# Flamingo block, attention phase: rescheduling of the next batch's context-turn and key-projection pieces across TensorE, ScalarE and VectorE

A Trainium2 kernel in raw Bass, reviewed for correctness before it was run.

## The reference

~~~python
import numpy as np
import jax
import jax.numpy as jnp
def _softmax(x, axis=-1):
    return jax.nn.softmax(x, axis=axis)
def _gelu(x):
    return jax.nn.gelu(x, approximate=True)
def _silu(x):
    return jax.nn.silu(x)
def _sigmoid(x):
    return jax.nn.sigmoid(x)
def _layernorm(x, axis=-1, eps=1e-05):
    m = jnp.mean(x, axis=axis, keepdims=True)
    v = jnp.var(x, axis=axis, keepdims=True)
    return (x - m) / jnp.sqrt(v + eps)
def _scatter_add(tgt, idx, src, axis=0):
    return tgt.at[idx].add(src)
def _segment_sum(src, seg, n):
    return jax.ops.segment_sum(src, seg, n)
kernel_name = 'mk_flamingo_gated_d1_seqx_r4_484079'
def setup_inputs(seed: int=0):
    np.random.seed(seed)
    _w = jnp.asarray
    def _rec_inputs():
        import jax
        import jax.numpy as jnp
        _rk = jax.random.key(seed)
        x = -0.0002928 + 1 * jax.random.normal(jax.random.fold_in(_rk, 1), (16, 112, 256), jnp.float32)
        _lenS = 112 - jax.random.randint(jax.random.fold_in(_rk, 7), (16,), 0, max(1, 112 // 4) + 1, jnp.int32)
        _lenS2 = 375 - jax.random.randint(jax.random.fold_in(_rk, 8), (16,), 0, max(1, 375 // 4) + 1, jnp.int32)
        _ctx_1024P = jax.random.normal(jax.random.fold_in(_rk, 11), (16, 16, 256), jnp.float32)
        _ctx_1024c = jax.random.dirichlet(jax.random.fold_in(_rk, 511), 0.3 * jnp.ones((16,), jnp.float32), (16, 375))
        _ctx_1024t = jnp.einsum('bsk,bkd->bsd', _ctx_1024c, _ctx_1024P)
        _ctx_1024t = _ctx_1024t * jax.lax.rsqrt(jnp.mean(jnp.square(_ctx_1024t)) + 1e-12) * 0.953939
        ctx_1024 = -1.39393e-06 + 0.999914 * (_ctx_1024t + 0.3 * jax.random.normal(jax.random.fold_in(_rk, 611), (16, 375, 256), jnp.float32))
        fside_BxSxS2_0 = jax.random.uniform(jax.random.fold_in(_rk, 12), (16, 112, 375), jnp.float32, 0.0, 1)
        _validS = jnp.arange(112)[None, :] < _lenS[:, None]
        _validS2 = jnp.arange(375)[None, :] < _lenS2[:, None]
        _causal = jnp.tril(jnp.ones((112, 112), dtype=bool))
        mask_BxSxS2_ik1 = jnp.where(jnp.broadcast_to(_validS2[:, None, :], (16, 112, 375)), 1, 0).astype(jnp.int32)
        _g = jax.random.normal(jax.random.fold_in(_rk, 9001), (2, 1), jnp.float32)
        _g = jnp.sign(_g) * jnp.maximum(jnp.abs(_g), 1.0) + (_g == 0) * 1.0
        g_xattn = _g[0]
        g_ffn = _g[1]
        return (x, ctx_1024, fside_BxSxS2_0, mask_BxSxS2_ik1, g_xattn, g_ffn)
    x, ctx_1024, fside_BxSxS2_0, mask_BxSxS2_ik1, g_xattn, g_ffn = _rec_inputs()
    def _L0_xattn_setup():
        import jax, jax.numpy as jnp
        import numpy as np
        NUM_HEADS = 16
        HIDDEN = 256
        B, S = (2, 512)
        def _split_heads(x, H):
            b, s, d = x.shape
            return x.reshape(b, s, H, d // H).transpose(0, 2, 1, 3)
        key = jax.random.key(seed)
        ks = jax.random.split(key, 14)
        D = HIDDEN
        scale = 1.0 / np.sqrt(D)
        inp = {'query': jax.random.normal(ks[0], (B, S, D), jnp.float32), 'key_in': jax.random.normal(ks[1], (B, S, D), jnp.float32), 'value': jax.random.normal(ks[2], (B, S, D), jnp.float32), 'group_prob': jax.random.uniform(ks[3], (B, S, S), jnp.float32), 'mask': jax.random.randint(ks[4], (B, S, S), 0, 2, jnp.int32), 'wq_k': jax.random.normal(ks[5], (D, D), jnp.float32) * scale, 'wq_b': jnp.zeros((D,), jnp.float32), 'wk_k': jax.random.normal(ks[6], (D, D), jnp.float32) * scale, 'wk_b': jnp.zeros((D,), jnp.float32), 'wv_k': jax.random.normal(ks[7], (D, D), jnp.float32) * scale, 'wv_b': jnp.zeros((D,), jnp.float32), 'wo_k': jax.random.normal(ks[8], (D, D), jnp.float32) * scale, 'wo_b': jnp.zeros((D,), jnp.float32)}
        return inp
    _L0_xattn_all = _L0_xattn_setup()
    _L0_xattn_in = {k: v for k, v in _L0_xattn_all.items() if k in ('wq_k', 'wq_b', 'wk_k', 'wk_b', 'wv_k', 'wv_b', 'wo_k', 'wo_b')}
    del _L0_xattn_all
    def _L0_ffn_setup():
        import jax, jax.numpy as jnp
        import numpy as np
        D, H, O, E, TOPK = (256, 1024, 256, 8, 2)
        B, S = (4, 256)
        key = jax.random.key(seed)
        ks = jax.random.split(key, 12)
        std = 0.02
        return {'hidden_states': jax.random.normal(ks[0], (B, S, D), dtype=jnp.float32), 'norm_weight': jnp.ones((D,), dtype=jnp.float32), 'router_w': jax.random.normal(ks[1], (E, D), dtype=jnp.float32) * std, 'sw1': jax.random.normal(ks[2], (D, H), dtype=jnp.float32) * (1.0 / np.sqrt(D)), 'sb1': jnp.zeros((H,), dtype=jnp.float32), 'sw2': jax.random.normal(ks[3], (H, O), dtype=jnp.float32) * (1.0 / np.sqrt(H)), 'sb2': jnp.zeros((O,), dtype=jnp.float32), 'ew1': jax.random.normal(ks[4], (E, D, H), dtype=jnp.float32) * (1.0 / np.sqrt(D)), 'eb1': jnp.zeros((E, H), dtype=jnp.float32), 'ew2': jax.random.normal(ks[5], (E, H, O), dtype=jnp.float32) * (1.0 / np.sqrt(H)), 'eb2': jnp.zeros((E, O), dtype=jnp.float32)}
    _L0_ffn_all = _L0_ffn_setup()
    _L0_ffn_in = {k: v for k, v in _L0_ffn_all.items() if k in ('norm_weight', 'router_w', 'sw1', 'sb1', 'sw2', 'sb2', 'ew1', 'eb1', 'ew2', 'eb2')}
    del _L0_ffn_all
    return {'x': x, 'ctx_1024': ctx_1024, 'fside_BxSxS2_0': fside_BxSxS2_0, 'mask_BxSxS2_ik1': mask_BxSxS2_ik1, 'g_xattn': g_xattn, 'g_ffn': g_ffn, 'L0_xattn_wq_k': _L0_xattn_in['wq_k'], 'L0_xattn_wq_b': _L0_xattn_in['wq_b'], 'L0_xattn_wk_k': _L0_xattn_in['wk_k'], 'L0_xattn_wk_b': _L0_xattn_in['wk_b'], 'L0_xattn_wv_k': _L0_xattn_in['wv_k'], 'L0_xattn_wv_b': _L0_xattn_in['wv_b'], 'L0_xattn_wo_k': _L0_xattn_in['wo_k'], 'L0_xattn_wo_b': _L0_xattn_in['wo_b'], 'L0_ffn_norm_weight': _L0_ffn_in['norm_weight'], 'L0_ffn_router_w': _L0_ffn_in['router_w'], 'L0_ffn_sw1': _L0_ffn_in['sw1'], 'L0_ffn_sb1': _L0_ffn_in['sb1'], 'L0_ffn_sw2': _L0_ffn_in['sw2'], 'L0_ffn_sb2': _L0_ffn_in['sb2'], 'L0_ffn_ew1': _L0_ffn_in['ew1'], 'L0_ffn_eb1': _L0_ffn_in['eb1'], 'L0_ffn_ew2': _L0_ffn_in['ew2'], 'L0_ffn_eb2': _L0_ffn_in['eb2']}
def reference(x, ctx_1024, fside_BxSxS2_0, mask_BxSxS2_ik1, g_xattn, g_ffn, L0_xattn_wq_k, L0_xattn_wq_b, L0_xattn_wk_k, L0_xattn_wk_b, L0_xattn_wv_k, L0_xattn_wv_b, L0_xattn_wo_k, L0_xattn_wo_b, L0_ffn_norm_weight, L0_ffn_router_w, L0_ffn_sw1, L0_ffn_sb1, L0_ffn_sw2, L0_ffn_sb2, L0_ffn_ew1, L0_ffn_eb1, L0_ffn_ew2, L0_ffn_eb2):
    import jax
    import jax.numpy as jnp
    def _L0_xattn_ref(query, key_in, value, group_prob, mask, wq_k, wq_b, wk_k, wk_b, wv_k, wv_b, wo_k, wo_b):
        import jax, jax.numpy as jnp
        import numpy as np
        NUM_HEADS = 16
        HIDDEN = 256
        B, S = (2, 512)
        def _split_heads(x, H):
            b, s, d = x.shape
            return x.reshape(b, s, H, d // H).transpose(0, 2, 1, 3)
        H = NUM_HEADS
        dh = query.shape[-1] // H
        q = _split_heads(query @ wq_k + wq_b, H)
        k = _split_heads(key_in @ wk_k + wk_b, H)
        v = _split_heads(value @ wv_k + wv_b, H)
        logits = jnp.einsum('bhqd,bhkd->bhqk', q, k) / jnp.sqrt(jnp.asarray(dh, q.dtype))
        neg = (1.0 - mask.astype(q.dtype)) * -1000000000.0
        logits = logits + neg[:, None, :, :]
        attn = jax.nn.softmax(logits, axis=-1)
        attn = attn * group_prob[:, None, :, :]
        out = jnp.einsum('bhqk,bhkd->bhqd', attn, v)
        out = out.transpose(0, 2, 1, 3).reshape(query.shape[0], -1, H * dh)
        return out @ wo_k + wo_b
    def _L0_ffn_ref(hidden_states, norm_weight, router_w, sw1, sb1, sw2, sb2, ew1, eb1, ew2, eb2):
        import jax, jax.numpy as jnp
        import numpy as np
        D, H, O, E, TOPK = (256, 1024, 256, 8, 2)
        B, S = (4, 256)
        b, s, d = hidden_states.shape
        var = jnp.mean(jnp.square(hidden_states), axis=-1, keepdims=True)
        normed = hidden_states * jax.lax.rsqrt(var + 1e-08) * norm_weight
        shared = jnp.maximum(normed @ sw1 + sb1, 0.0) @ sw2 + sb2
        flat = normed.reshape(-1, d)
        T = flat.shape[0]
        probs = jax.nn.sigmoid(flat @ router_w.T)
        scores, idx = jax.lax.top_k(probs, TOPK)
        w = scores / (jnp.sum(scores, axis=-1, keepdims=True) + 1e-06)
        comb = jnp.zeros((T, E), dtype=flat.dtype)
        comb = comb.at[jnp.arange(T)[:, None], idx].add(w)
        h = jnp.maximum(jnp.einsum('td,edh->teh', flat, ew1) + eb1[None, :, :], 0.0)
        eo = jnp.einsum('teh,eho->teo', h, ew2) + eb2[None, :, :]
        routed = jnp.einsum('teo,te->to', eo, comb)
        return shared + routed.reshape(b, s, -1)
    x = x + jnp.tanh(g_xattn[0]) * _L0_xattn_ref(_layernorm(x, axis=-1), ctx_1024, ctx_1024, fside_BxSxS2_0, mask_BxSxS2_ik1, L0_xattn_wq_k, L0_xattn_wq_b, L0_xattn_wk_k, L0_xattn_wk_b, L0_xattn_wv_k, L0_xattn_wv_b, L0_xattn_wo_k, L0_xattn_wo_b)
    x = x + jnp.tanh(g_ffn[0]) * _L0_ffn_ref(_layernorm(x, axis=-1), L0_ffn_norm_weight, L0_ffn_router_w, L0_ffn_sw1, L0_ffn_sb1, L0_ffn_sw2, L0_ffn_sb2, L0_ffn_ew1, L0_ffn_eb1, L0_ffn_ew2, L0_ffn_eb2)
    return x
_drawn_inputs = setup_inputs
def setup_inputs(seed=0):
    import zlib
    import numpy as np
    out = dict(_drawn_inputs(seed))
    spreads = {'L0_xattn_wq_b': (0.0, 0.1),
     'L0_xattn_wk_b': (0.0, 0.1),
     'L0_xattn_wv_b': (0.0, 0.1),
     'L0_xattn_wo_b': (0.0, 0.1),
     'L0_ffn_norm_weight': (1.0, 0.2),
     'L0_ffn_sb1': (0.0, 0.1),
     'L0_ffn_sb2': (0.0, 0.1),
     'L0_ffn_eb1': (0.0, 0.1),
     'L0_ffn_eb2': (0.0, 0.1)}
    factors = {}
    for name, (base, spread) in spreads.items():
        noise = np.random.default_rng([zlib.crc32(name.encode()), seed]).standard_normal(out[name].shape)
        drawn = base * np.exp(spread * noise) if base else spread * noise
        out[name] = jnp.asarray(drawn.astype(out[name].dtype))
    for name, factor in factors.items():
        out[name] = (out[name] * factor).astype(out[name].dtype)
    return out
~~~

## The kernel before

This version passed the check below.

Parts that the change does not touch are left out, as marked.

~~~python
from contextlib import ExitStack
import concourse.bass as bass
from concourse import mybir
F32, F16, I32 = mybir.dt.float32, mybir.dt.float16, mybir.dt.int32
ALU = mybir.AluOpType
ACT = mybir.ActivationFunctionType
AX = mybir.AxisListType
P = 128
B, S, D = 16, 112, 256
S2, H = 375, 16
DH = D // H
T = B * S
NT = T // P
NTP = 8
KC = 3
KP = S2 // KC
ND = D // P
E, F = 8, 1024
NF = F // P
TILE = 256
ST = T // TILE
RT = (2 * T + E * (TILE - 1)) // TILE
ZT = -(-(RT + 2) // (B - 2))
ROWS = ZT * (B - 2) * TILE
assert ROWS >= (RT + 2) * TILE
RW = 2 * D + 4
YPAD = 4
YROWS = YPAD + 2 * T
SMALLS = 9
PROBS = 8
PREP = 4
BIAS_TILES = 2
LEAD = 3
ZEROS = B - 2
QB = 4
QC = B // QB
Q_TILES = [range(-(-c * QB * S // P), -(-(c + 1) * QB * S // P)) for c in range(QC)]
W_ORDER = (1, 0, 2, 3)
HI, LO = 0, 1
PASSES = ((HI, HI), (HI, LO), (LO, HI))
ORDER = [h + d for h in range(0, H, 4) for d in (0, 2, 1, 3)]
SLOT = 64
STACK = 3 * DH
Q_PARTS, K_PARTS = (HI, LO, HI), (HI, HI, LO)
BACK = 2
LN_EPS, RMS_EPS = 1e-5, 1e-8
BIG = 3.0e38
def flamingo_block(nc, x, ctx, gp, mask, g_xattn, g_ffn, wq, bq, wk, bk, wv, bv, wo, bo, nw, router,
# ... lines 49 to 51 left out
    k_scratch = nc.dram_tensor("k_scratch", (B, H, STACK, S2), F16, kind="Internal").ap()
    q_scratch = nc.dram_tensor("q_scratch", (H, STACK, T), F16, kind="Internal").ap()
    x_sent = nc.dram_tensor("x_sent", (ROWS, RW), F16, kind="Internal").ap()
    y_back = nc.dram_tensor("y_back", (YROWS, D), F32, kind="Internal").ap()
    with ExitStack() as st:
        def sb(name, shape, dt):
            return st.enter_context(nc.sbuf_tensor(name, shape, dt))
        def sem(name):
            return st.enter_context(nc.semaphore(name))
# ... lines 61 to 134 left out
        PAD = 2 * DH
# ... lines 136 to 138 left out
        NX = 2 * ND * F // 2 // D
        y_sb = sb("y_sb", [P, TILE // P, D], F32)
        zero = y_sb[:, :, :].rearrange("p a d -> p (a d)").bitcast(F16)
        ps = st.enter_context(nc.psum_tensor("ps", [P, 8, 512], F32))
        SC, PT, OB, PR = (0, 1), (2, 3), (4, 5), (6, 7)
# ... lines 144 to 185 left out
        SC_FREE, PROBS_FREE, PT_FREE, AT_FREE, O_FREE, Y_FREE = 2, PROBS, 2, 2, 2, 1
        def bank(n, rows, cols):
            return ps[0:rows, n, 0:cols]
        POOL_HEADS = (0, 4, 8, 12)
        NPOOL, NDVE = len(POOL_HEADS), H - len(POOL_HEADS)
# ... lines 191 to 467 left out
        def _(act):
# ... lines 469 to 475 left out
                                   ACT.Copy).then_inc(xn_hi, 1)
            def queries_high(c):
                for m in range(ND):
                    act.wait_ge(q_mm, ND * c + m + 1)
                    act.activation(qT[:, HI, m, c * QB * S:(c + 1) * QB * S], bank(OB[m], P, QB * S), ACT.Identity,
                                   bias=bcol[:, m:m + 1]).then_inc(q_hi, 1)
            def prep_piece(b, k, p):
                act.wait_ge(prep_mm, 7 * b + k + 1)
                if k < 2:
                    act.activation(ctxT[:, :, k].rearrange("p a (c n) -> p a c n", c=KC), turned_ctx(k)[:, :, :, 0:KP],
                                   ACT.Copy).then_inc(prep_act, 1)
                elif k < 4:
                    if not (isinstance(b, int) and b == 0):
                        act.wait_ge(k_out, 96 * b)
                    act.activation(kT[:, HI, k - 2], bank(PR[k - 2], P, S2), ACT.Identity,
                                   bias=bcol[:, k:k + 1]).then_inc(prep_act, 1)
                elif k == 6:
                    act.activation(gpT[:, p], bank(PR[1], KP, KC * S).rearrange("p (c q) -> p c q", c=KC), ACT.Copy).then_inc(prep_act, 1)
                elif k == 4:
                    if isinstance(b, int) and b == 0:
                        act.wait_ge(pad_zero, 2)
                    act.activation(head_columns(p, 0, 2), bank(PR[1], KP, 2 * D).rearrange("p (c h d) -> p c h d", c=2, h=H),
                                   ACT.Copy).then_inc(prep_act, 1)
                else:
                    act.activation(head_columns(p, 2, 3), bank(PR[0], KP, D).rearrange("p (c h d) -> p c h d", c=1, h=H),
                                   ACT.Copy).then_inc(prep_act, 1)
            def head_columns(p, first, end):
                return values_pad[p][:, first:end, 0:H * PAD].rearrange("p c (h e) -> p c h e", h=H)[:, :, :, DH:PAD]
            def take_sums(t, p):
                act.wait_ge(rT_mm, t + 1)
                act.wait_ge(o_read, t + O_FREE)
                act.activation(rT[:, :, :], turned_sums(p), ACT.Copy).then_inc(rT_made, 1)
            def split_out(t):
                act.wait_ge(o_read, t + 1 + O_FREE)
                act.activation(oT[:, HI, :, bass.ds(t * S, S)], o32[:, :, :], ACT.Copy).then_inc(oT_hi, 1)
            weights_high(W_ORDER[0])
            act.wait_ge(small_T, 1)
            act.activation(bcol[:, 0:2], bank(PR[0], P, 4)[:, 0:2], ACT.Copy, scale=0.25).then_inc(small_out, 1)
            act.activation(bcol[:, 2:4], bank(PR[0], P, 4)[:, 2:4], ACT.Copy).then_inc(small_out, 1)
            weights_high(W_ORDER[1])
            act.wait_ge(dve_ask, 1)
            act.activation(nrm[:, 1], nrm[:, 0], ACT.Sqrt).then_inc(act_gave, 1)
            for k in range(4):
                prep_piece(0, k, 0)
            turned_high(Q_TILES[0])
            turned_high(Q_TILES[1])
            queries_high(0)
            weights_high(W_ORDER[2])
            weights_high(W_ORDER[3])
            act.wait_ge(in_small, 16 * SMALLS)
            act.activation(bv_pair[:, HI], bv_in[:, :], ACT.Copy).then_inc(w_hi, 1)
            for c in range(1, QC):
                if c + 1 < QC:
                    turned_high(Q_TILES[c + 1])
                queries_high(c)
            for k in range(4, 7):
                prep_piece(0, k, 0)
            act.wait_ge(small_T, 3)
            act.activation(b1[:, :, :], bank(PT[0], P, NF * (E + 1)).rearrange("p (f e) -> p f e", f=NF), ACT.Copy).then_inc(small_out, 1)
            act.activation(routerT[:, HI], bank(PT[1], P, ND * E).rearrange("p (c e) -> p c e", c=ND), ACT.Copy).then_inc(small_out, 1)
            act.activation(gates[:, :], gates[:, :], ACT.Tanh).then_inc(act_gave, 1)
            def copy_probs(t, n):
                act.wait_ge(pt_made, 16 * t + n + 1 + PROBS_FREE)
                act.wait_ge(av_made, 8 * t + n // 2 - 1 + AT_FREE)
                act.activation(probsT[:, n % 4], bank(PT[n % 2], KP, KC * S).rearrange("p (c q) -> p c q", c=KC), ACT.Copy).then_inc(pt_copied, 1)
            pieces = {0: 1, 3: 2, 5: 3, 11: 4, 13: 5, 14: 6}
            def step(t, p, first=False, t_next=True, t_after=True):
                act.wait_ge(rr_made, t + 1)
                for n in range(H):
                    act.wait_ge(sc_read, 16 * t + n + 1 + SC_FREE)
                    act.activation(probs[:, n % PROBS], probs[:, n % PROBS], ACT.Exp, bias=negmax[:, p, n:n + 1], scale=-1.0,
                                   accum_out=rowsum[:, p, ORDER[n]:ORDER[n] + 1]).then_inc(exp_made, 1)
                    if n - LEAD + 1 in POOL_HEADS:
                        copy_probs(t, n - LEAD + 1)
                    if t_next and n in pieces:
                        prep_piece(t + 1, pieces[n], 1 - p)
                    if t_after and n == H - 1:
                        prep_piece(t + 2, 0, p)
                    if n == 6 and not first:
                        take_sums(t - 1, 1 - p)
                    if n == 10 and not first:
                        split_out(t - 1)
            prep_piece(1, 0, 1)
            step(0, 0, first=True)
            with act.Fori(0, B // 2 - 2) as i:
                step(2 * i + 1, 1)
                step(2 * i + 2, 0)
            step(B - 3, 1)
            step(B - 2, 0, t_after=False)
            step(B - 1, 1, t_next=False, t_after=False)
            take_sums(B - 1, 1)
            split_out(B - 1)
            act.wait_ge(in_w1, 16)
            act.activation(w1[:, 0, HI], w1s[:, :, :], ACT.Copy).then_inc(w1_hi, 1)
            act.wait_ge(in_w2, 16)
            act.activation(w2[:, 0, HI], w2s[:, :, :], ACT.Copy).then_inc(w2_hi, 1)
            act.wait_ge(dve_ask, 2)
            act.activation(nrm[:, 1], nrm[:, 0], ACT.Sqrt).then_inc(act_gave, 1)
            def turned(i):
                act.wait_ge(n2_T, i + 1)
                act.activation(x2T[:, :, :, i * P:(i + 1) * P].rearrange("p a c t -> p (a c) t"),
                               ps[:, i % 4, 0:D].bitcast(F16).rearrange("p (c t) -> p c t", t=P), ACT.Copy).then_inc(n2_Ts, 1)
            act.wait_ge(root_made, 1)
            for i in range(NT):
                act.wait_ge(n2_made, i + 1)
                act.activation(xpair[:, i, 0:D], xn2[:, i], ACT.Copy, scale=nrm[:, 2, i:i + 1]).then_inc(n2_hi, 1)
                if i >= 2:
                    turned(i - 2)
            turned(NT - 2)
            turned(NT - 1)
            def split_high(n, p):
                act.wait_ge(in_w1, 16 * n + 16)
                act.activation(w1[:, p, HI], w1s[:, :, :], ACT.Copy).then_inc(w1_hi, 1)
            def activate(i, e):
                for f in range(NF):
                    act.wait_ge(h_mm, NF * i + (f | 1) + 1)
                    act.activation(hid32[:, f], ps[:, f // 2 % 4, f % 2 * TILE:(f % 2 + 1) * TILE], ACT.Relu,
                                   bias=b1[:, f, e:e + 1]).then_inc(h_relu, 1)
            def take_tile(r):
                act.wait_ge(xT_mm, r + 1)
                act.activation(xT[:, :, :], ps[:, 6, 0:2 * TILE].bitcast(F16).rearrange("p (c t) -> p c t", c=2 * ND),
                               ACT.Copy).then_inc(xT_made, 1)
            def load_tile(r):
                act.dma_start(xin[:, :, :], x_sent[bass.ds(r * TILE, TILE)].rearrange("(a p) c -> p a c", p=P)).then_inc(x_in, 16)
            activate(0, E)
            split_high(1, 1)
            with act.Fori(1, ST) as i:
                activate(i, E)
            act.wait_ge(dve_ask, 3)
            act.activation(top[:, 6:8], top[:, 6:8], ACT.Exp, scale=-1.0).then_inc(act_gave, 1)
            take_tile(0)
            act.wait_ge(words_taken, 1)
            load_tile(1)
            act.wait_ge(tiles_made, 1)
            for e in range(E):
                first = act.value_load(tile_of[0:1, e:e + 1], min_val=e, max_val=RT)
                end = act.value_load(tile_of[0:1, e + 1:e + 2], min_val=e + 1, max_val=RT)
                if e + 1 < E:
                    split_high(e + 2, e % 2)
                with act.Fori(first, end) as r:
                    activate(r + ST, e)
                    take_tile(r + 1)
                    taken = act.compute_val(r + 2)
                    act.wait_ge(consts, 3)
                    act.wait_ge(words_taken, taken)
                    load_tile(r + 2)
            loaded = act.compute_val(end * 16 + 32)
            act.wait_ge(consts, 3)
            act.wait_ge(x_in, loaded)
        @block.tensor
        def _(pe):
# ... lines 627 to 630 left out
                for i in tiles:
                    pe.wait_ge(xn_made, i + 1)
                    if i >= 4:
                        pe.wait_ge(xn_lo, i - 3)
                    for c in range(ND):
                        mm = pe.transpose(ps[:, i % 4, c * P:(c + 1) * P], xn[:, i % NX, c * P:(c + 1) * P], ident[:, :])
                    mm.then_inc(xn_T, 1)
            def queries(c):
                pe.wait_ge(w_lo, 2)
                pe.wait_ge(xn_hi, Q_TILES[c].stop)
                pe.wait_ge(xn_lo, Q_TILES[c].stop)
                for m in range(ND):
                    if c > 0:
                        pe.wait_ge(q_lo, ND * (c - 1) + m + 1)
                    parts = [(w, a, k) for k in range(ND) for w, a in PASSES]
                    for j, (w, a, k) in enumerate(parts):
                        mm = pe.matmul(bank(OB[m], P, QB * S), wpair[:, 0, w, k, m * P:(m + 1) * P],
                                       xnT[:, a, k, c * QB * S:(c + 1) * QB * S], start=(j == 0), stop=(j == len(parts) - 1))
                    mm.then_inc(q_mm, 1)
            def turn_ctx(b, k):
                if k == 0:
                    pe.wait_ge(ctx_lo, b + 1)
                    if isinstance(b, int) and b == 0:
                        pe.wait_ge(small_out, 2)
                    else:
                        pe.wait_ge(prep_act, 7 * b - 1)
                elif not (isinstance(b, int) and b == 0):
                    pe.wait_ge(prep_act, 7 * b)
                for a in range(2):
                    for c in range(KC):
                        mm = pe.transpose(turned_ctx(k)[:, a, c, 0:KP], ctx_pair[:, a, c, k * P:(k + 1) * P], ident16[0:KP, 0:KP])
                mm.then_inc(prep_mm, 1)
            def keys(b, m, part):
                if part == 0:
                    pe.wait_ge(prep_act, 7 * b + 2)
                    if isinstance(b, int) and b == 0 and m == 0:
                        pe.wait_ge(w_lo, 1)
                for j, (w, a) in enumerate(PASSES):
                    mm = pe.matmul(bank(PR[m], P, S2), wpair[:, 1, w, part, m * P:(m + 1) * P], ctxT[:, a, part],
                                   start=(part == 0 and j == 0), stop=(part == 1 and j == 2))
                if part == 1:
                    mm.then_inc(prep_mm, 1)
            def turn_gp(b, p, n):
                pe.wait_ge(in_gp[p], 16 * n)
                pe.wait_ge(prep_act, 7 * b + 5)
                for c in range(KC):
                    mm = pe.transpose(ps[0:KP, PR[1], c * S:(c + 1) * S], gp_in[:, p, c * KP:(c + 1) * KP], ident[0:S, 0:S])
                mm.then_inc(prep_mm, 1)
            def vals(b, c, part):
                if c == 0 and part == 0:
                    pe.wait_ge(prep_lo, 2 * b + 2)
                    if isinstance(b, int) and b == 0:
                        pe.wait_ge(w_lo, 5)
                        pe.wait_ge(consts, 4)
                to = ps[0:KP, PR[0] if c == 2 else PR[1], c % 2 * D:c % 2 * D + D]
                if part == 0:
                    for a in range(2):
                        pe.matmul(to, ones16[0:1, 0:KP], bv_pair[0:1, a], start=(a == 0), stop=False)
                for j, (a, w) in enumerate(PASSES):
                    mm = pe.matmul(to, ctxT[:, a, part, c * KP:(c + 1) * KP], wpair[:, 2, w, part], start=False, stop=(part == 1 and j == 2))
                if part == 1 and c > 0:
                    mm.then_inc(prep_mm, 1)
            def prep_slot(b, n, p, loads):
                if n < 2:
                    turn_ctx(b, n)
                elif 3 <= n < 7:
                    keys(b, (n - 3) // 2, (n - 3) % 2)
                elif 9 <= n < 15:
                    vals(b, (n - 9) // 2, (n - 9) % 2)
                elif n == 15:
                    turn_gp(b, p, loads)
            def turn_sums(t, p):
                pe.wait_ge(rr_made, t + 1 + O_FREE)
                for c in range(ND):
                    mm = pe.transpose(turned_sums(p)[:, c], rrow[:, c * H // ND:(c + 1) * H // ND].rearrange("q h d -> q (h d)"),
                                      ident[0:S, 0:S])
                mm.then_inc(rT_mm, 1)
            def scores(t, n, p, loaded=None):
                h = ORDER[n]
                if n % (H // ND) == 0:
                    pe.wait_ge(k_in[p][n // (H // ND)], loaded)
                    pe.wait_ge(qb_made, 2 * t + 1 + n // (H // ND))
                pe.wait_ge(sc_read, 16 * t + n + 1)
                rows = slice(h % 2 * SLOT, h % 2 * SLOT + STACK)
                pe.matmul(bank(SC[n % 2], S, S2), qb[rows, p, h // 2], kst[rows, p, h // 2], start=True, stop=True).then_inc(sc_made, 1)
            def turn_probs(t, n):
                if n in POOL_HEADS:
                    pe.wait_ge(gp_times, NPOOL * t + by_pool(n))
                else:
                    pe.wait_ge(exp_made, 16 * t + n + 1)
                if n - 2 in POOL_HEADS:
                    pe.wait_ge(pt_copied, NPOOL * t + by_pool(n - 2))
                else:
                    pe.wait_ge(pt_read, NDVE * t + by_dve(n - 2) + PT_FREE)
                for c in range(KC):
                    mm = pe.transpose(ps[0:KP, PT[n % 2], c * S:(c + 1) * S], probs[:, n % PROBS, c * KP:(c + 1) * KP], ident[0:S, 0:S])
                mm.then_inc(pt_made, 1)
            def values(t, n, p):
                if n == 0:
                    pe.wait_ge(o_read, t + 1)
                    pe.wait_ge(prep_act, 7 * t + 7)
                pe.wait_ge(pt_read, NDVE * t + by_dve(n + 1) + PT_FREE)
                if n in POOL_HEADS or n + 1 in POOL_HEADS:
                    pe.wait_ge(pt_copied, NPOOL * t + by_pool(n + 1))
                for c in range(KC):
                    for k in (n, n + 1):
                        h = ORDER[k]
                        half, row = h // (H // ND), h % (H // ND) // 2 * PAD
                        first = h * PAD + (DH if h % 2 == 0 else 0)
                        mm = pe.matmul(ps[row:row + PAD, OB[p], half * S:(half + 1) * S], values_pad[p][:, c, first:first + PAD],
                                       probsT[:, k % 4, c], start=(h % 2 == 0 and c == 0), stop=(h % 2 == 1 and c == KC - 1))
                mm.then_inc(av_made, 1)
            pe.sem_inc(pt_made, PROBS_FREE)
            pe.sem_inc(av_made, AT_FREE)
            for n in range(7):
                prep_slot(0, n, 0, 1)
            turn_x(Q_TILES[0])
            for c in range(QC):
                if c + 1 < QC:
                    turn_x(Q_TILES[c + 1])
                queries(c)
            for n in range(7, H):
                prep_slot(0, n, 0, 1)
            pe.wait_ge(in_small, 16 * SMALLS)
            pe.wait_ge(xn_lo, NT)
            for f in range(NF):
                mm = pe.transpose(ps[:, PT[0], f * (E + 1):(f + 1) * (E + 1)], b1_in[:, f * P:(f + 1) * P], ident[0:E + 1, 0:E + 1])
            mm.then_inc(small_T, 1)
            for c in range(ND):
                mm = pe.transpose(ps[:, PT[1], c * E:(c + 1) * E], r_in[:, c * P:(c + 1) * P], ident[0:E, 0:E])
            mm.then_inc(small_T, 1)
            for n in range(LEAD + 1):
                scores(0, n, 0, 32)
            for n in range(PREP):
                prep_slot(1, n, 1, 1)
            def step(t, p, loads, loaded, loaded_next, first=False, t_next=True, t_after=True):
                for n in range(H):
                    turn_probs(t, n)
                    ahead = n + LEAD + 1
                    if ahead < H:
                        scores(t, ahead, p, loaded)
                    elif t_next:
                        scores(t + 1, ahead - H, 1 - p, loaded_next)
                    if n % 2 == 0:
                        if n > 0:
                            values(t, n - 2, p)
                        elif not first:
                            values(t - 1, H - 2, 1 - p)
                    if n == 3 and not first:
                        turn_sums(t - 1, 1 - p)
                    if n + PREP < H and t_next:
                        prep_slot(t + 1, n + PREP, 1 - p, loads)
                    if n + PREP >= H and t_after:
                        prep_slot(t + 2, n + PREP - H, p, None)
            pe.wait_ge(small_out, 4)
            pe.wait_ge(w_lo, 6)
            step(0, 0, 1, 32, 32, first=True)
            with pe.Fori(0, B // 2 - 2) as i:
                step(2 * i + 1, 1, i + 2, i * 32 + 32, i * 32 + 64)
                step(2 * i + 2, 0, i + 2, i * 32 + 64, i * 32 + 64)
            step(B - 3, 1, B // 2, 32 * B // 2 - 32, 32 * B // 2)
            step(B - 2, 0, B // 2, 32 * B // 2, 32 * B // 2, t_after=False)
            step(B - 1, 1, None, 32 * B // 2, None, t_next=False, t_after=False)
            values(B - 1, H - 2, 1)
            turn_sums(B - 1, 1)
            pe.wait_ge(oT_hi, B)
            pe.wait_ge(oT_lo, B)
            for i in range(NT):
                if i >= 2:
                    pe.wait_ge(x2_made, i - 1)
                parts = [(a, w, k) for k in range(ND) for a, w in PASSES]
                for j, (a, w, k) in enumerate(parts):
                    mm = pe.matmul(bank(OB[i % 2], P, D), oT[:, a, k, i * P:(i + 1) * P], wpair[:, 3, w, k],
                                   start=(j == 0), stop=(j == len(parts) - 1))
                mm.then_inc(pj_mm, 1)
            def route(i):
                pe.wait_ge(n2_Ts, i + 1)
                parts = [(a, w, k) for k in range(ND) for a in range(2) for w in range(2)]
                for j, (a, w, k) in enumerate(parts):
                    mm = pe.matmul(ps[:, PR[1], P + i * E:P + (i + 1) * E], x2T[:, a, k, i * P:(i + 1) * P], routerT[:, w, k],
                                   start=(j == 0), stop=(j == len(parts) - 1))
                mm.then_inc(rl_mm, 1)
            for i in range(NT):
                pe.wait_ge(n2_hi, i + 1)
                pe.wait_ge(n2_lo, i + 1)
                if i >= 4:
                    pe.wait_ge(n2_Ts, i - 3)
                for c in range(2 * ND):
                    mm = pe.transpose(ps[:, i % 4, 0:D].bitcast(F16)[:, c * P:(c + 1) * P], xpair[:, i, c * P:(c + 1) * P], ident16[:, :])
                mm.then_inc(n2_T, 1)
                if i >= 3:
                    route(i - 3)
            for i in range(NT - 3, NT):
                route(i)
            def turn_tile(r):
                pe.wait_ge(x_in, 16 * r + 16)
                for a in range(TILE // P):
                    for c in range(2 * ND):
                        mm = pe.transpose(ps[:, 6, 0:2 * TILE].bitcast(F16)[:, c * TILE + a * P:c * TILE + (a + 1) * P],
                                          xin[:, a, c * P:(c + 1) * P], ident16[:, :])
# ... lines 831 to 881 left out
        def _(dve):
# ... lines 883 to 920 left out
            def queries_low(c):
                for m in range(ND):
                    dve.wait_ge(q_hi, ND * c + m + 1)
                    cols = slice(c * QB * S, (c + 1) * QB * S)
                    dve.scalar_tensor_tensor(qT[:, LO, m, cols], bank(OB[m], P, QB * S), bcol[:, m:m + 1], qT[:, HI, m, cols],
                                             ALU.add, ALU.subtract).then_inc(q_lo, 1)
            def keys_low(b, m):
                dve.wait_ge(prep_act, 7 * b + 3 + m)
                dve.scalar_tensor_tensor(kT[:, LO, m], bank(PR[m], P, S2), bcol[:, 2 + m:3 + m], kT[:, HI, m],
# ... lines 930 to 934 left out
            for m in range(ND):
                keys_low(0, m)
            norm_x(Q_TILES[1])
            turned_low(Q_TILES[0])
            norm_x(Q_TILES[2])
            turned_low(Q_TILES[1])
            queries_low(0)
            weights_low(W_ORDER[2])
            weights_low(W_ORDER[3])
            dve.wait_ge(w_hi, 5)
            dve.tensor_tensor(bv_pair[:, LO], bv_in[:, :], bv_pair[:, HI], ALU.subtract).then_inc(w_lo, 1)
            for c in range(1, QC):
                if c + 2 < QC:
                    norm_x(Q_TILES[c + 2])
                if c + 1 < QC:
                    turned_low(Q_TILES[c + 1])
                queries_low(c)
            dve.wait_ge(small_out, 4)
            dve.tensor_tensor(routerT[:, LO], bank(PT[1], P, ND * E).rearrange("p (c e) -> p c e", c=ND), routerT[:, HI], ALU.subtract).then_inc(w_lo, 1)
            dve.wait_ge(act_gave, 2)
            dve.tensor_scalar(bo_bc[:, :], bo_bc[:, :], gates[:, 0:1], None, ALU.mult).then_inc(bo_made, 1)
            dve.sem_inc(sc_read, SC_FREE)
            dve.sem_inc(pt_read, PT_FREE)
            dve.sem_inc(o_read, O_FREE)
            dve.sem_inc(rr_made, O_FREE)
            def mask_scores(t, n, p):
                if n == 0:
                    dve.wait_ge(neg_made, t + 1)
                head = dve.compute_val(16 * t + n + 1)
                dve.wait_ge(neg_made, 1)
                dve.wait_ge(sc_made, head)
                dve.wait_ge(pt_made, head)
                dve.tensor_tensor_reduce(probs[:, n % PROBS], bank(SC[n % 2], S, S2), neg[:, p], -1.0, BIG, ALU.add, ALU.min,
                                         negmax[:, p, n:n + 1]).then_inc(sc_read, 1)
            def weigh(t, n, p):
                dve.wait_ge(pt_made, 16 * t + n + 1 + PROBS_FREE)
                dve.wait_ge(av_made, 8 * t + n // 2 - 1 + AT_FREE)
                dve.tensor_tensor(probsT[:, n % 4], bank(PT[n % 2], KP, KC * S).rearrange("p (c q) -> p c q", c=KC),
                                  gpT[:, p], ALU.mult).then_inc(pt_read, 1)
            def invert_sums(t, p):
                dve.wait_ge(exp_made, 16 * t + 16)
                if not (isinstance(t, int) and t == 0):
                    dve.wait_ge(rT_mm, t)
                dve.reciprocal(rinv[:, :], rowsum[:, p]).then_inc(ri_made, 1)
                dve.wait_ge(ri_made, t + 1)
                dve.tensor_copy(rrow[:, :, :], rinv[:, :].unsqueeze(2).to_broadcast([S, H, DH])).then_inc(rr_made, 1)
            def divide(t, p):
                dve.wait_ge(av_made, 8 * t + 8 + AT_FREE)
                dve.wait_ge(rT_made, t + 1)
                dve.tensor_tensor(o32[:, :, :], bank(OB[p], P, ND * S).rearrange("p (c q) -> p c q", c=ND), rT[:, :, :],
                                  ALU.mult).then_inc(o_read, 1)
            def split_out(t):
                dve.wait_ge(oT_hi, t + 1)
                cols = bass.ds(t * S, S)
                dve.tensor_tensor(oT[:, LO, :, cols], o32[:, :, :], oT[:, HI, :, cols], ALU.subtract).then_inc(oT_lo, 1)
            for n in range(LEAD):
                mask_scores(0, n, 0)
            def step(t, p, first=False, prep=True):
                for n in range(H):
                    if n + LEAD < H:
                        mask_scores(t, n + LEAD, p)
                    elif prep:
                        mask_scores(t + 1, n + LEAD - H, 1 - p)
                    if n not in POOL_HEADS:
                        weigh(t, n, p)
                    if prep and n in (1, 4):
                        keys_low(t + 1, n // 4)
                    if n == 2 and not first:
                        invert_sums(t - 1, 1 - p)
                    if n == 6 and not first:
                        divide(t - 1, 1 - p)
                    if n == 9 and not first:
                        split_out(t - 1)
            step(0, 0, first=True)
            with dve.Fori(0, B // 2 - 1) as i:
                step(2 * i + 1, 1)
                step(2 * i + 2, 0)
            step(B - 1, 1, prep=False)
            invert_sums(B - 1, 1)
            divide(B - 1, 1)
            split_out(B - 1)
            for i in range(NT):
                dve.wait_ge(pj_mm, i + 1)
                if i == 0:
                    dve.wait_ge(resid, -(-NT // BIAS_TILES))
                dve.scalar_tensor_tensor(x_sb[:, i], bank(OB[i % 2], P, D), gates[:, 0:1], x_sb[:, i], ALU.mult, ALU.add).then_inc(x2_made, 1)
                if i >= 1:
                    dve.wait_ge(x2_made, i)
                    dve.bn_stats(stats[:, i - 1], x_sb[:, i - 1])
            dve.wait_ge(x2_made, NT)
            then(dve.bn_stats(stats[:, NT - 1], x_sb[:, NT - 1]))
            for i in range(NT):
                last = dve.bn_aggr(mv[:, i], stats[:, i])
            then(last)
            then(dve.tensor_scalar(nrm[:, 4], mv[:, :, 1], LN_EPS, RMS_EPS, ALU.add, ALU.mult))
            dve.tensor_tensor(nrm[:, 0], nrm[:, 4], mv[:, :, 1], ALU.add).then_inc(dve_ask, 1)
            def center(tiles):
                for i in tiles:
                    dve.scalar_tensor_tensor(xn2[:, i], x_sb[:, i], mv[:, i, 0:1], nw_bc[:, :], ALU.subtract, ALU.mult).then_inc(n2_made, 1)
            center(range(2))
            inverse_root(3)
            dve.sem_inc(root_made, 1)
            center(range(2, NT))
            for i in range(NT):
                dve.wait_ge(n2_hi, i + 1)
                dve.scalar_tensor_tensor(xpair[:, i, D:2 * D], xn2[:, i], nrm[:, 2, i:i + 1], xpair[:, i, 0:D],
                                         ALU.mult, ALU.subtract).then_inc(n2_lo, 1)
            dve.wait_ge(rl_mm, NT)
            dve.wait_ge(sum_zero, E + 3)
            logit = ps[:, PR[1], P:P + NT * E].rearrange("p (i e) -> p i e", e=E)
            def spread(col):
                return col.unsqueeze(2).to_broadcast([P, NT, E])
            def choose(src, n):
                then(dve.tensor_reduce(top[:, n], src, AX.X, ALU.max))
                then(dve.tensor_tensor(rt[:, 3], src, spread(top[:, n]), ALU.is_equal))
                then(dve.tensor_tensor(rt[:, 3], rt[:, 3], order[:, :].unsqueeze(1).to_broadcast([P, NT, E]), ALU.mult))
                then(dve.tensor_reduce(top[:, 2 + n], rt[:, 3], AX.X, ALU.max))
                then(dve.tensor_tensor(rt[:, n], rt[:, 3], spread(top[:, 2 + n]), ALU.is_equal))
            def running(buf, n, pad, steps):
                for k in range(steps):
                    src, to = buf(k % 2), buf((k + 1) % 2)
                    then(dve.tensor_tensor(to[:, pad:pad + n], src[:, pad:pad + n], src[:, pad - 2 ** k:pad - 2 ** k + n], ALU.add))
            choose(logit, 0)
            then(dve.scalar_tensor_tensor(rt[:, 2], rt[:, 0], -BIG, logit, ALU.mult, ALU.add))
            choose(rt[:, 2], 1)
            then(dve.tensor_tensor(before[:, 0, NTP:NTP + NT], rt[:, 0], rt[:, 1], ALU.add))
            then(dve.tensor_copy(count16[:, 0], before[:, 0, NTP:NTP + NT]))
            running(lambda k: before[:, k], NT, NTP, 4)
            then(dve.tensor_copy(count16[:, 1], before[:, 0, NTP - 1:NTP - 1 + NT]))
            dve.tensor_copy(count16[:, 2, 0], before[:, 0, NTP + NT - 1]).then_inc(cnt_made, 1)
            dve.tensor_copy(xwords[:, :, 1], top[:, 2]).then_inc(word_made, 1)
            def place_pairs():
# ... lines 1067 to 1144 left out
_INS = ['x', 'ctx_1024', 'fside_BxSxS2_0', 'mask_BxSxS2_ik1', 'g_xattn', 'g_ffn', 'L0_xattn_wq_k', 'L0_xattn_wq_b',
# ... lines 1146 to 1148 left out
_OUTS = [((B, S, D), 'float32')]
def kernel(**inputs):
# ... lines 1151 to 1156 left out
    for name in _INS:
        a = _np.ascontiguousarray(inputs[name])
        arrays[f"in_{name}_dram"] = a
        args.append(nc.dram_tensor(f"in_{name}_dram", a.shape, _mybir.dt.from_np(a.dtype), kind="ExternalInput").ap())
    for i, (shape, dtype) in enumerate(_OUTS):
        dt = _mybir.dt.from_np(_np.dtype(dtype))
        args.append(nc.dram_tensor(f"out_{i}_dram", shape, dt, kind="ExternalOutput").ap())
# ... lines 1164 to 1168 left out
~~~

## The change

The change shifts the software pipeline that prepares batch t+1 while batch t's heads are processed. ScalarE copies both turned context halves back to back at the end of a step. TensorE then starts the key projection one slot later, so its first wait is already met, and ScalarE and VectorE take the key results correspondingly later. In the prologue, batch 1's context turns move ahead of the first scores so that ScalarE can take both copies before its first step.

~~~diff
--- before.py
+++ after.py
@@ -537,9 +537,9 @@
             def copy_probs(t, n):
                 act.wait_ge(pt_made, 16 * t + n + 1 + PROBS_FREE)
                 act.wait_ge(av_made, 8 * t + n // 2 - 1 + AT_FREE)
                 act.activation(probsT[:, n % 4], bank(PT[n % 2], KP, KC * S).rearrange("p (c q) -> p c q", c=KC), ACT.Copy).then_inc(pt_copied, 1)
-            pieces = {0: 1, 3: 2, 5: 3, 11: 4, 13: 5, 14: 6}
+            pieces = {4: 2, 6: 3, 11: 4, 13: 5, 14: 6}
             def step(t, p, first=False, t_next=True, t_after=True):
                 act.wait_ge(rr_made, t + 1)
                 for n in range(H):
                     act.wait_ge(sc_read, 16 * t + n + 1 + SC_FREE)
@@ -550,13 +550,15 @@
                     if t_next and n in pieces:
                         prep_piece(t + 1, pieces[n], 1 - p)
                     if t_after and n == H - 1:
                         prep_piece(t + 2, 0, p)
+                        prep_piece(t + 2, 1, p)
                     if n == 6 and not first:
                         take_sums(t - 1, 1 - p)
                     if n == 10 and not first:
                         split_out(t - 1)
             prep_piece(1, 0, 1)
+            prep_piece(1, 1, 1)
             step(0, 0, first=True)
             with act.Fori(0, B // 2 - 2) as i:
                 step(2 * i + 1, 1)
                 step(2 * i + 2, 0)
@@ -692,10 +694,10 @@
                     mm.then_inc(prep_mm, 1)
             def prep_slot(b, n, p, loads):
                 if n < 2:
                     turn_ctx(b, n)
-                elif 3 <= n < 7:
-                    keys(b, (n - 3) // 2, (n - 3) % 2)
+                elif 4 <= n < 8:
+                    keys(b, (n - 4) // 2, (n - 4) % 2)
                 elif 9 <= n < 15:
                     vals(b, (n - 9) // 2, (n - 9) % 2)
                 elif n == 15:
                     turn_gp(b, p, loads)
@@ -758,12 +760,12 @@
             mm.then_inc(small_T, 1)
             for c in range(ND):
                 mm = pe.transpose(ps[:, PT[1], c * E:(c + 1) * E], r_in[:, c * P:(c + 1) * P], ident[0:E, 0:E])
             mm.then_inc(small_T, 1)
+            for n in range(PREP):
+                prep_slot(1, n, 1, 1)
             for n in range(LEAD + 1):
                 scores(0, n, 0, 32)
-            for n in range(PREP):
-                prep_slot(1, n, 1, 1)
             def step(t, p, loads, loaded, loaded_next, first=False, t_next=True, t_after=True):
                 for n in range(H):
                     turn_probs(t, n)
                     ahead = n + LEAD + 1
@@ -996,10 +998,10 @@
                     elif prep:
                         mask_scores(t + 1, n + LEAD - H, 1 - p)
                     if n not in POOL_HEADS:
                         weigh(t, n, p)
-                    if prep and n in (1, 4):
-                        keys_low(t + 1, n // 4)
+                    if prep and n in (2, 5):
+                        keys_low(t + 1, n // 5)
                     if n == 2 and not first:
                         invert_sums(t - 1, 1 - p)
                     if n == 6 and not first:
                         divide(t - 1, 1 - p)
~~~

## The check

The check is the build for the chip, then a run in the instruction-level simulator with its race detector on. The run must end, and the outputs must be finite and agree with the reference within bounds. The ways it can end:

A. it passes
B. a data race: two accesses to the same memory (SBUF, PSUM or DRAM) that nothing orders, a PSUM bank conflict among them
C. a semaphore race: a wait that different increments can meet, or an increment or clear that is not ordered with a wait and can change what the wait sees
D. deadlock or hang: instructions wait on each other for ever, whether the build finds the cycle, the simulator stops, or the run times out
E. NaN or inf turns up in an output or on the way
F. wrong values: finite, but they differ from the reference by more than the check allows
G. a read of memory that was never written or still holds another tile's data, or an access out of bounds
H. the build refuses the kernel: no space, an operand or instruction that the hardware rules do not allow, or a check of the builder such as low-precision accumulation
I. the chip stops the program with an error

## The review, before the run

The main semaphores touched are `prep_mm`, `prep_act`, `prep_lo` and `k_out`. The buffers are PR[0], PR[1], `ctxT` and `kT`.

**Counts.** TensorE still raises `prep_mm` seven times per batch: two turns, two keys, two values, one gp. Keys sit in slots 4..7 and values in 9..14, so no slots collide. `(n - 4) // 2, (n - 4) % 2` gives (0,0), (0,1), (1,0), (1,1). ScalarE's order per batch is still 0..6. Pieces 0 and 1 run at n=15 of the step two before, or in the prologue for batch 1. Pieces 2..6 run at n=4, 6, 11, 13, 14. Batch 15 gets pieces 0 and 1 in `step(B - 3, 1)` and the rest in step B-2. `n // 5` maps 2 to 0 and 5 to 1.

**Deadlock, the main risk.** For step t preparing t+1:
- TensorE n=0, `keys(t+1,0,0)`, waits for `prep_act` 7(t+1)+2. ScalarE supplies it at n=15 of step t-1, from turns issued at TensorE n=12 and n=13 of that step.
- The turn at n=13 needs `prep_act` 7(t+1), which is piece 6 at ScalarE n=14. That piece precedes the new wait.
- TensorE n=13 also needs mask 15 (VectorE n=12) and weigh 11. Neither needs ScalarE past n=15. The `k_in` wait at TensorE n=12 already stood before piece 0.
- VectorE n=2, `keys_low(t+1,0)`, waits for piece 2 at ScalarE n=4. Exp 4 needs mask 4, issued at VectorE n=1. Piece 2's `prep_mm` arrives at TensorE n=1. `k_out` concerns only earlier batches.
- TensorE n=3 runs `turn_sums(t-1)` before `keys(t+1,1,1)`. It waits for `invert_sums` at VectorE n=2, behind `keys_low(t+1,0)`. That depends on nothing later than TensorE n=2, so there is no cycle.
- VectorE n=5, `keys_low(t+1,1)`, waits for piece 3 at ScalarE n=6. This needs mask 6 (VectorE n=3), `copy_probs(t,4)` (turn at TensorE n=4) and keys (1,1) at TensorE n=3.
- TensorE n=5, `vals`, waits for `prep_lo` 2b+2. Before that wait it has issued `turn_probs(t,5)`, which VectorE's `weigh(t,5)` needs. This is the tightest place, and it closes.

**Prologue.** `prep_slot(1, 0..3)` now only turns context, because slots 2 and 3 are empty. It waits for `prep_act` 6 and 7, which ScalarE reaches with batch 0's pieces, and for `ctx_lo` 2. Scores 0..3 follow and depend on VectorE masks, not on ScalarE's step. ScalarE's `prep_piece(1, 1, 1)` needs `prep_mm` 9, which those turns supply. The producer of `ctx_lo` is not shown. In the earlier version `prep_piece(1,0,1)` also needed it before any exp, so it cannot depend on exp. A dependence on the first scores is conceivable but unlikely.

**Buffers.**
- `ctxT[:, :, 1]` is overwritten earlier, but `prep_mm` for `turn_ctx(b,1)` comes after all of batch b-1's values in TensorE order. Safe.
- `kT` high is guarded by `act.wait_ge(k_out, 96 * b)`. `kT` low inherits this through `prep_act`. Safe.
- PR banks: keys start after both copies (`7 * b + 2`), and VectorE reads after ScalarE through `prep_act`. Values overwrite only after `prep_lo`. No two engines share a PR bank unordered.

**Accumulation.** `turn_sums` now falls between the two parts of the m=1 key group. The PSUM page of the Trainium skill says a starting matmul clears the written bits of its whole bank on the 32-partition quadrants it touches, so a bank shared on those quadrants would lose a partial sum. The definition of `turned_sums` is hidden. It needs ND*S = 224 fp32 columns per p. SC uses 375 of 512 columns, PR up to all 512 and PT uses 336, while OB uses 224, so only OB has room. Safe by inference.

**Numerics and build.** Operands, shapes, dtypes and matmul order within each sum are unchanged. The loop holds as many register-valued waits as before.

Least trust: the hidden Pool and sync order around `ctx_lo`, and the bank of `turned_sums`.

Chances: A 89%, B 3%, C 1%, D 4%, E 0.5%, F 1%, G 0.5%, H 0.7%, I 0.3%.

Forecast: A

## The result

The version deadlocked.

~~~text
DeadlockException: Deadlock detected!
simulate(): machine quiescent with 32 timeline(s) still parked — deadlock:
  core 0 I-1555: parked on SemWait { wait: SyncWait { sync_type: semaphore, id: 142, ant_name: Some("prep_mm"), wait_mode: sem_ge_imm, wait_value: Some(4), wait_reg: None }, receive_overhead_ns: 8 }
  core 0 I-1557: parked on DeviceAcquire { device: Engine { engine: Activation, component: WAIT_STAGE }, role: OTHER, parts: DeviceParts { mask: 65535, mode: 0 } }
  core 0 I-1559: parked on DeviceAcquire { device: Engine { engine: Activation, component: WAIT_STAGE }, role: OTHER, parts: DeviceParts { mask: 65535, mode: 0 } }
  core 0 I-1561: parked on DeviceAcquire { device: Engine { engine: Activation, component: WAIT_STAGE }, role: OTHER, parts: DeviceParts { mask: 65535, mode: 0 } }
  core 0 I-1563: parked on DeviceAcquire { device: Engine { engine: Activation, component: WAIT_STAGE }, role: OTHER, parts: DeviceParts { mask: 65535, mode: 0 } }
  core 0 I-1565: parked on DeviceAcquire { device: Engine { engine: Activation, component: WAIT_STAGE }, role: OTHER, parts: DeviceParts { mask: 65535, mode: 0 } }
  core 0 I-1567: parked on DeviceAcquire { device: Engine { engine: Activation, component: WAIT_STAGE }, role: OTHER, parts: DeviceParts { mask: 65535, mode: 0 } }
  core 0 I-1569: parked on DeviceAcquire { device: Engine { engine: Activation, component: WAIT_STAGE }, role: OTHER, parts: DeviceParts { mask: 65535, mode: 0 } }
  core 0 I-1571: parked on DeviceAcquire { device: Engine { engine: Activation, component: WAIT_STAGE }, role: OTHER, parts: DeviceParts { mask: 65535, mode: 0 } }
  core 0 I-1579: parked on DeviceAcquire { device: Engine { engine: Activation, component: ISSUE_QUEUE }, role: OTHER, parts: DeviceParts { mask: 65535, mode: 0 } }
  core 0 I-2871: parked on SemWait { wait: SyncWait { sync_type: semaphore, id: 124, ant_name: Some("xn_made"), wait_mode: sem_ge_imm, wait_value: Some(5), wait_reg: None }, receive_overhead_ns: 12 }
  core 0 I-654: parked on SemWait { wait: SyncWait { sync_type: semaphore, id: 132, ant_name: Some("q_in0"), wait_mode: sem_ge_imm, wait_value: Some(32), wait_reg: None }, receive_overhead_ns: 35 }
  core 0 I-655: parked on DeviceAcquire { device: Engine { engine: Pool, component: WAIT_STAGE }, role: OTHER, parts: DeviceParts { mask: 65535, mode: 0 } }
  core 0 I-656: parked on DeviceAcquire { device: Engine { engine: Pool, component: WAIT_STAGE }, role: OTHER, parts: DeviceParts { mask: 65535, mode: 0 } }
  core 
~~~

## The repair

A later version passed the same check. Against the failing version:

~~~diff
--- before.py
+++ after.py
@@ -532,38 +532,36 @@
                 prep_piece(0, k, 0)
             act.wait_ge(small_T, 3)
             act.activation(b1[:, :, :], bank(PT[0], P, NF * (E + 1)).rearrange("p (f e) -> p f e", f=NF), ACT.Copy).then_inc(small_out, 1)
             act.activation(routerT[:, HI], bank(PT[1], P, ND * E).rearrange("p (c e) -> p c e", c=ND), ACT.Copy).then_inc(small_out, 1)
             act.activation(gates[:, :], gates[:, :], ACT.Tanh).then_inc(act_gave, 1)
             def copy_probs(t, n):
                 act.wait_ge(pt_made, 16 * t + n + 1 + PROBS_FREE)
                 act.wait_ge(av_made, 8 * t + n // 2 - 1 + AT_FREE)
                 act.activation(probsT[:, n % 4], bank(PT[n % 2], KP, KC * S).rearrange("p (c q) -> p c q", c=KC), ACT.Copy).then_inc(pt_copied, 1)
-            pieces = {4: 2, 6: 3, 11: 4, 13: 5, 14: 6}
+            pieces = {0: 1, 4: 2, 6: 3, 11: 4, 13: 5, 14: 6}
             def step(t, p, first=False, t_next=True, t_after=True):
                 act.wait_ge(rr_made, t + 1)
                 for n in range(H):
                     act.wait_ge(sc_read, 16 * t + n + 1 + SC_FREE)
                     act.activation(probs[:, n % PROBS], probs[:, n % PROBS], ACT.Exp, bias=negmax[:, p, n:n + 1], scale=-1.0,
                                    accum_out=rowsum[:, p, ORDER[n]:ORDER[n] + 1]).then_inc(exp_made, 1)
                     if n - LEAD + 1 in POOL_HEADS:
                         copy_probs(t, n - LEAD + 1)
                     if t_next and n in pieces:
                         prep_piece(t + 1, pieces[n], 1 - p)
                     if t_after and n == H - 1:
                         prep_piece(t + 2, 0, p)
-                        prep_piece(t + 2, 1, p)
                     if n == 6 and not first:
                         take_sums(t - 1, 1 - p)
                     if n == 10 and not first:
                         split_out(t - 1)
             prep_piece(1, 0, 1)
-            prep_piece(1, 1, 1)
             step(0, 0, first=True)
             with act.Fori(0, B // 2 - 2) as i:
                 step(2 * i + 1, 1)
                 step(2 * i + 2, 0)
             step(B - 3, 1)
             step(B - 2, 0, t_after=False)
             step(B - 1, 1, t_next=False, t_after=False)
             take_sums(B - 1, 1)
             split_out(B - 1)
@@ -738,54 +736,57 @@
                     for k in (n, n + 1):
                         h = ORDER[k]
                         half, row = h // (H // ND), h % (H // ND) // 2 * PAD
                         first = h * PAD + (DH if h % 2 == 0 else 0)
                         mm = pe.matmul(ps[row:row + PAD, OB[p], half * S:(half + 1) * S], values_pad[p][:, c, first:first + PAD],
                                        probsT[:, k % 4, c], start=(h % 2 == 0 and c == 0), stop=(h % 2 == 1 and c == KC - 1))
                 mm.then_inc(av_made, 1)
             pe.sem_inc(pt_made, PROBS_FREE)
             pe.sem_inc(av_made, AT_FREE)
-            for n in range(7):
+            for n in range(8):
                 prep_slot(0, n, 0, 1)
             turn_x(Q_TILES[0])
             for c in range(QC):
                 if c + 1 < QC:
                     turn_x(Q_TILES[c + 1])
                 queries(c)
-            for n in range(7, H):
+            for n in range(8, H):
                 prep_slot(0, n, 0, 1)
             pe.wait_ge(in_small, 16 * SMALLS)
             pe.wait_ge(xn_lo, NT)
             for f in range(NF):
                 mm = pe.transpose(ps[:, PT[0], f * (E + 1):(f + 1) * (E + 1)], b1_in[:, f * P:(f + 1) * P], ident[0:E + 1, 0:E + 1])
             mm.then_inc(small_T, 1)
             for c in range(ND):
                 mm = pe.transpose(ps[:, PT[1], c * E:(c + 1) * E], r_in[:, c * P:(c + 1) * P], ident[0:E, 0:E])
             mm.then_inc(small_T, 1)
-            for n in range(PREP):
+            for n in range(2):
                 prep_slot(1, n, 1, 1)
             for n in range(LEAD + 1):
                 scores(0, n, 0, 32)
             def step(t, p, loads, loaded, loaded_next, first=False, t_next=True, t_after=True):
                 for n in range(H):
                     turn_probs(t, n)
                     ahead = n + LEAD + 1
                     if ahead < H:
                         scores(t, ahead, p, loaded)
                     elif t_next:
                         scores(t + 1, ahead - H, 1 - p, loaded_next)
                     if n % 2 == 0:
                         if n > 0:
                             values(t, n - 2, p)
                         elif not first:
                             values(t - 1, H - 2, 1 - p)
                     if n == 3 and not first:
                         turn_sums(t - 1, 1 - p)
+                    if first and n == 0:
+                        for m in range(2, PREP):
+                            prep_slot(t + 1, m, 1 - p, loads)
                     if n + PREP < H and t_next:
                         prep_slot(t + 1, n + PREP, 1 - p, loads)
                     if n + PREP >= H and t_after:
                         prep_slot(t + 2, n + PREP - H, p, None)
             pe.wait_ge(small_out, 4)
             pe.wait_ge(w_lo, 6)
             step(0, 0, 1, 32, 32, first=True)
             with pe.Fori(0, B // 2 - 2) as i:
                 step(2 * i + 1, 1, i + 2, i * 32 + 32, i * 32 + 64)
@@ -993,20 +994,20 @@
                 mask_scores(0, n, 0)
             def step(t, p, first=False, prep=True):
                 for n in range(H):
                     if n + LEAD < H:
                         mask_scores(t, n + LEAD, p)
                     elif prep:
                         mask_scores(t + 1, n + LEAD - H, 1 - p)
                     if n not in POOL_HEADS:
                         weigh(t, n, p)
-                    if prep and n in (2, 5):
-                        keys_low(t + 1, n // 5)
+                    if prep and n in (2, 4):
+                        keys_low(t + 1, n // 4)
                     if n == 2 and not first:
                         invert_sums(t - 1, 1 - p)
                     if n == 6 and not first:
                         divide(t - 1, 1 - p)
                     if n == 9 and not first:
                         split_out(t - 1)
             step(0, 0, first=True)
             with dve.Fori(0, B // 2 - 1) as i:
                 step(2 * i + 1, 1)
~~~

## Which parts matter

Each of these was run through the same check:

- the repair without its part at lines 764 to 764 (from `for n in range(PREP):`) of the failing version: passed the check
- the repair without its part at lines 783 to 1003 (from `if n + PREP < H and t_next:`) of the failing version: passed the check
- the repair without its part at lines 554 to 554 (from `prep_piece(t + 2, 1, p)`) of the failing version: failed with a data race ("RaceCondition: Single-core race (core 0) / WRITE(ctxT) without proper synchronization with prior op WRITE(ctxT) which is Activation instruction #69, but this WRITE is only synchronized with Activation instructions through #66. / Prior Instruction I-1681 : ACT Activation wait:S[prep_mm]>=16 out=[dt.float16@ctxT_set+375:[[1500, 128], [750, 2], [1, 375]]] in=[dt.float16@ps_set+7168:[[8192, 128], [128, 6], [1, 125]], 0, 1, 0] func=ActivationFunctionType.Copy  update:S[prep_act]++1")
- only the part of the repair at lines 541 to 541 (from `pieces = {4: 2, 6: 3, 11: 4, 13: 5, 14: 6}`) of the failing version: deadlocked, as before
- only the part of the repair at lines 554 to 554 (from `prep_piece(t + 2, 1, p)`) of the failing version: deadlocked, as before
- only the part of the repair at lines 754 to 754 (from `for n in range(7, H):`) of the failing version: deadlocked, as before

## Why

The fault lies between the new slot numbers and a prologue loop that the change left alone.

The change moves the key projection from slots 3..6 to slots 4..7, in `elif 4 <= n < 8:`. `keys` raises `prep_mm` only for `part == 1`. Batch 0's second key increment therefore moves from slot 6 to slot 7.

The TensorE prologue still splits batch 0 at slot 7. It runs `for n in range(7):`, then `turn_x` and `queries`, then `for n in range(7, H):`. In the old numbering the first loop covered both turns and both key groups, which makes four increments of `prep_mm`. In the new numbering it makes only three. The fourth comes after the whole query loop.

Three engines then close a cycle.

- **TensorE.** `Q_TILES[0]` is `range(0, 4)`, since ceil(448 / 128) = 4, and `Q_TILES[1]` starts at tile 4. In the trip c = 0 of the query loop, `turn_x(Q_TILES[1])` waits for `xn_made` 5. In code order this waiter stands before slot 7. The message shows a wait parked on `xn_made` 5.
- **VectorE.** The prologue runs `keys_low(0, m)` for both m and only then `norm_x(Q_TILES[1])`. `keys_low(0, 1)` waits for `prep_act` 7 * 0 + 3 + 1 = 4. Tile 4 is normalised behind that wait.
- **ScalarE.** The fourth `prep_act` comes from `prep_piece(0, 3, 0)`, which first waits for `prep_mm` 7 * 0 + 3 + 1 = 4. The message shows I-1555 parked there, with the Activation queue behind it.

So TensorE waits for VectorE's tile 4, VectorE waits for ScalarE's piece 3, and ScalarE waits for TensorE's slot 7. Slot 7 stands behind TensorE's own wait. The Pool wait on `q_in0` is consistent with work further downstream, but its producers are left out.

**The cure.** `for n in range(8):` puts `keys(0, 1, 1)` back before `turn_x`, so `prep_mm` reaches 4 and the cycle opens. This removes the cause and does not merely quiet the check.

`for n in range(8, H):` goes with it, so that slot 7 is not issued twice. On its own that line deadlocked as before, as the arithmetic requires: the first loop still stops at slot 6. By the code this pair is what opens the cycle. The pair alone was not run, so no run shows that it passes the check by itself.

**Lines that do not open this cycle.**

- Changing `range(PREP)` to `range(2)` for batch 1 does nothing, since slots 2 and 3 are empty. The repair without it passed.
- The `if first and n == 0:` block also calls only empty slots. It and the change of `keys_low` from n = 5 to n = 4 fall inside one part, without which the repair passed.
- Moving piece 1 back to n = 0 takes three edits: the entry `0: 1`, the removal of `prep_piece(t + 2, 1, p)`, and the removal of `prep_piece(1, 1, 1)`. The first two were each run alone and still deadlocked.

The race seen when only `prep_piece(t + 2, 1, p)` is kept comes from issuing piece 1 twice. Its wait of 16 is 7 * 2 + 1 + 1, which is batch 2, piece 1. That mixed version writes this half of `ctxT` at n = 15 of step 0 and again at n = 0 of step 1. It does not show that piece 1 at n = 15 is wrong on its own.

**Not settled.** No run has the two prologue loops repaired with piece 1 issued at n = 15 and not also at n = 0. The body of `norm_x` is left out; that it raises `xn_made` follows from its name, its place and the parked wait.

## On a chip

A chip would hang in the same way, because each of the three engines waits for an increment that stands behind another one's wait. The Trainium skill page on debugging hangs names an unsatisfiable set of semaphore waits as a cause of kernel hangs; the cycle itself follows from the code.

## The review in hindsight

The review ranked deadlock as the main risk but traced it only through the steady steps and through batch 1's turns. Its counting step stopped short here: "TensorE still raises `prep_mm` seven times per batch: two turns, two keys, two values, one gp." The total is right, but the position of each increment in TensorE's stream was not checked for batch 0.

Its prologue paragraph opens with "`prep_slot(1, 0..3)` now only turns context" and takes batch 0's pieces as given, without a look at how batch 0's own slots are issued. For batch 0 the same slot function is called by `for n in range(7):` and `for n in range(7, H):`, both printed and both unchanged. The literal 7 was the old end of the key slots.

Three printed places would have shown the fault before any run. Slot 7 is now `keys(0, 1, 1)` and falls into the second loop. ScalarE's `for k in range(4):` needs `prep_mm` 4 early. VectorE's `keys_low(0, m)` stands before `norm_x(Q_TILES[1])`, which TensorE needs before it can leave the query loop.

The doubts it did name, the hidden producer of `ctx_lo` and the bank of `turned_sums`, play no part in this failure.

## What to carry to other kernels

When a change renumbers the slots of a software pipeline, find every caller that splits the slot range by a literal, above all unchanged loops in the prologue. A correct total of increments per batch is not enough: check which increments each engine issues before its next blocking wait. Trace the first batch separately, because its pieces may be interleaved with set-up work that the steady loop does not contain.
